# A change to a kernel

A Trainium2 kernel in raw Bass. Each change is traced through the code before it is run; then its result is given, and at the end why.

## The inputs

The reference program's inputs, by name, type and shape:

~~~text
x: float32 [32, 56, 256]
ctx_512: float32 [32, 1500, 64]
L0_xattn_Wq: float32 [2048, 256]
L0_xattn_w_kc_q: float32 [16, 128, 192]
L0_xattn_w_kc_kv: float32 [16, 128, 64]
L0_xattn_W_qr: float32 [16, 192, 64]
L0_xattn_W_kr: float32 [16, 64, 64]
L0_xattn_Wo: float32 [256, 2048]
L0_ffn_gate_weight: float32 [16, 256]
L0_ffn_expert_bias: float32 [16]
L0_ffn_gate_proj: float32 [16, 128, 256]
L0_ffn_up_proj: float32 [16, 128, 256]
L0_ffn_down_proj: float32 [16, 256, 128]
L0_ffn_shared_gate: float32 [128, 256]
L0_ffn_shared_up: float32 [128, 256]
L0_ffn_shared_down: float32 [256, 128]
L1_xattn_Wq: float32 [2048, 256]
L1_xattn_w_kc_q: float32 [16, 128, 192]
L1_xattn_w_kc_kv: float32 [16, 128, 64]
L1_xattn_W_qr: float32 [16, 192, 64]
L1_xattn_W_kr: float32 [16, 64, 64]
L1_xattn_Wo: float32 [256, 2048]
L1_ffn_gate_w: float32 [8, 256]
L1_ffn_w_up: float32 [704, 256]
L1_ffn_w_gate: float32 [704, 256]
L1_ffn_w_down: float32 [256, 704]
L1_ffn_up_A: float32 [8, 16, 256]
L1_ffn_up_B: float32 [8, 704, 16]
L1_ffn_gate_A: float32 [8, 16, 256]
L1_ffn_gate_B: float32 [8, 704, 16]
L1_ffn_down_A: float32 [8, 16, 704]
L1_ffn_down_B: float32 [8, 256, 16]
~~~

## The kernel

This version passes the check below. Parts that the changes do not touch are left out, as marked.

~~~python
from contextlib import ExitStack
import concourse.bass as bass
import numpy as np
from concourse import mybir
ALU = mybir.AluOpType
ACT = mybir.ActivationFunctionType
AX = mybir.AxisListType
F32 = mybir.dt.float32
F32R = mybir.dt.float32r
B, S, L, D = 32, 56, 1500, 256
H, HK, DC, DCQ, DR = 16, 128, 64, 192, 64
BG = 8
G = B // BG
NT = BG * S
NQ = H * S
HQ = NQ // 2
LT, LP = 12, 125
LB = L // 3
KT = D // 128
HALF = DCQ // 2
TQ = HQ // 4
NMAX = 8
NPAIR = H // 2
PAIR = 6
NPROB = 4
POOL_TILES, POOL_LAST = 11, 7
# ... lines 27 to 32 left out
ZP, ZC = 56, 8
RT = NT // 112
TR = NT // RT
NEG = -3.0e38
EPS = 1e-5
NB = G * BG
RANKS = 9
# ... lines 40 to 70 stand in the diff
    if layer == 0:
        for part in range(2):
            add("rope", 0, part)
    for part in range(2):
        add("rstd", 0, part)
    add("xsplit", 0)
    for n in range(SPLIT_AHEAD):
        add("wsplit", 0, n)
# ... lines 79 to 81 left out
    for g in range(G):
        first, old = BG * g, BG * g - 1
        if layer == 0:
            for n in range(H + 1):
# ... lines 86 to 116 left out
            for i in range(3):
                maximum(first + 1, i, (0, 1, PAIR)[i])
            add("query", g, NPAIR - 1, region=2)
            if g:
                add("attn", g - 1, 0, region=1)
            for c in range(3):
                add("smax", first, 3, c, region=(0, PAIR, 0)[c])
            if g:
                add("attn", g - 1, 1)
                add("attn", g - 1, 2)
            add("maxneg", first)
            maximum(first + 1, 3)
# ... lines 129 to 168 stand in the diff
            for t in range(LT):
                ahead = (j + 1, t + EARLY_MAX) if t + EARLY_MAX < LT else (j + 2, t + EARLY_MAX - LT)
                if layer == 0 and b == 0 and t == 0:
                    add("rotate", 2)
                    for part in range(2):
# ... lines 174 to 181 stand in the diff
                if last is not None:
                    add("mix", *last)
                    if last[1] == LT - 1:
                        add("context", last[0])
                last = (b, t)
                if t == 1 and j:
                    add("norm", b - 1, region=3)
                if j + 1 < BG and t == 9:
                    add("maxT", b + 1, region=3)
                if layer == 0 and t in (3, 4, 5) and b + 2 < NB:
                    add("keyT", b + 2, t - 3, region=3)
                if layer == 0 and t == LT - 1 and b + 2 < NB:
                    add("stash", b + 2)
                if ahead[0] < BG:
                    maximum(first + ahead[0], ahead[1])
# ... lines 197 to 223 left out
    for part in (0, 2, 1, 3):
        add("share", NB - 1, part)
    for piece in range(4):
# ... lines 227 to 231 left out
    elif step in (1, 2):
# ... lines 233 to 235 left out
    elif step in (4, 5):
# ... lines 237 to 239 left out
def moe_schedule():
    steps = []
    places = {"mean": 3, "var": 4, "route": 4, "cwT": 3}
    def add(kind, *key, region=None):
        steps.append((kind, key, places.get(kind, region)))
    def ahead(g, n):
# ... lines 246 to 282 left out
def ffn_schedule():
    steps = []
    places = {"mean": 1, "var": 1, "route": 1, "mask": 1, "lora": 1, "tokw": 0}
    def add(kind, *key, region=None):
        steps.append((kind, key, places.get(kind, region)))
# ... lines 288 to 296 left out
    first = {"mean": -3, "var": 0, "rstd1": 1, "route": 2, "rank1": 3, "mask": 4, "lora": 5}
# ... lines 298 to 309 left out
    def piece(name, g):
# ... lines 311 to 313 left out
        elif name in ("rstd0", "rstd1"):
# ... lines 315 to 318 left out
        elif name in ("rank0", "rank1"):
# ... lines 320 to 342 left out
class Regions:
    def __init__(self, steps, filled, drained):
        self.full, self.empty, self.at, self.before = filled, drained, {}, {}
        used = [0] * len(filled)
        meets = {PAIR: (PAIR, 4, 5), 4: (4, PAIR), 5: (5, PAIR)}
        for kind, key, region in steps:
# ... lines 349 to 357 left out
    def filled(self, kind, *key):
        r, n = self.at[kind, key]
        return self.full[r], n
# ... lines 361 to 363 left out
    def signal_filled(self, kind, *key):
        return self.full[self.at[kind, key][0]], 1
    def signal_drained(self, kind, *key):
        return self.empty[self.at[kind, key][0]], 1
# ... lines 368 to 382 left out
def build_program(nc, a, scratch, out):
    top = ExitStack()
    with top:
# ... lines 386 to 390 left out
        region = wide + single + [pair[:, 0, :], pair[:, 1, :], pair]
# ... lines 392 to 400 left out
        ones_row = sb("ones_row", [128, LP + 1], F32R)
        x_all = sb("x_all", [128, G, KT, NT])
        s_names = ["load", "setup_full", "setup_const", "setup_stored"] + [f"setup_{kind}_{n}" for kind in ("w1", "w2", "wvo") for n in range(2)] + [f"setup_copied_{i}" for i in range(2)]
        setup_sems = {n: top.enter_context(nc.semaphore(n)) for n in s_names}
        phase_names = (
            [f"filled_{i}" for i in range(7)] + [f"drained_{i}" for i in range(7)]
            + [f"ctx_loaded_{i}" for i in range(2)] + [f"expert_loaded_{i}" for i in range(E0 + 1)]
            + [f"head_loaded_{i}" for i in range(max(HSLOTS))] + [f"second_loaded_{i}" for i in range(HSLOTS[0])]
            + ["tables_loaded", "consts_loaded", "ffn_loaded", "shift_zeroed", "shift_loaded",
               "cen_half", "sq_half", "squared", "rstd", "normed", "x_high", "x_low",
               "rope_cos", "rope_sin", "rope_done", "keyh", "keys_twice_0", "keys_twice_1", "keys_twice_2",
               "keys_moved_0", "keys_moved_1", "keys_moved_2", "values_moved_0", "values_moved_1", "values_moved_2", "w_high", "w_low", "qcos", "qsin", "qrot", "qhigh",
               "maxneg", "premix", "mixed", "pool_sum", "dve_sum", "recip", "sums_packed", "packed_recip", "recip_stored", "recip_spread", "ctx_ready", "attn_half",
               "rank_step", "routed", "cw_zeroed", "cw_high", "e_high", "e_low", "gate_act", "hid_ready", "hid_high", "hid_low", "down_done",
               "ffn_high", "ffn_low", "lora_in", "lora_high", "lora_low", "tok_step", "tok_exp", "tokc", "gate_up", "gate_copied",
               "acc_done", "lora_z", "lora_done", "out_ready", "tokens_moved"])
        sems = {n: top.enter_context(nc.semaphore(n)) for n in phase_names}
        nums = [s.num for s in sems.values()]
        phase_range = range(min(nums), max(nums) + 1)
# ... lines 420 to 422 left out
        with nc.Block() as block:
            load = setup_sems["load"]
            @block.sync
            def _(sp):
                sp.dma_start(ident[:], a["ident"]).then_inc(load, 16)
                for dst, name in ((tie4, "tie4"), (tie8, "tie8"), (tie16, "tie16"), (bias0, "bias")):
                    src = a[name]
                    sp.dma_start(dst[:], src.broadcast_to([TR, src.shape[1]])).then_inc(load, 16)
                for g in range(G):
                    sp.dma_start(x_all[:, g, :, :], a["x"][g]).then_inc(load, 16)
                sp.wait_ge(load, 9 * 16)
            @block.vector
            def _(dve):
# ... lines 436 to 449 left out
        for layer in range(2):
# ... lines 451 to 454 left out
def merge_weights(nc, a, scratch, region, sems, sems_range, sb):
# ... lines 456 to 462 left out
    with ExitStack() as stack:
# ... lines 464 to 468 left out
             (0, "wvo"): sb("wvo_product0", [128, H // 2, D], stack=stack), (1, "wvo"): sb("wvo_product1", [128, H // 2, D], stack=stack)}
# ... lines 470 to 484 left out
        with nc.Block() as block:
            @block.sync
            def _(sp):
# ... lines 488 to 504 left out
            def _(pe):
# ... lines 506 to 530 left out
            def copies(eng, k, copy):
                for i, item in enumerate(items):
                    if i % 2 == k:
                        dst, (p, q), width = place(item)
                        src = banks[i % 8][p:q, 0:width]
# ... lines 536 to 538 left out
            def _(act):
                copies(act, 0, lambda dst, src: nc.scalar.activation(dst, src, ACT.Copy))
            @block.vector
            def _(dve):
                copies(dve, 1, nc.vector.tensor_copy)
        nc.all_engine_barrier(sems_to_clear=sems_range)
def attention(nc, layer, a, scratch, x_all, sems, phase_range, sb, stack, region, c):
    n = str(layer)
    def buf(name, shape, dt=F32):
        return sb(name + n, shape, dt, stack=stack)
# ... lines 549 to 552 left out
    NW, HSLOT = (H, NPAIR)[layer], HSLOTS[layer]
    wvo = buf("wvo", [128, H // 2, D])
# ... lines 555 to 564 left out
    w_in, w_low = split_in_place("w_low", [128, HSLOT, KT, width])
    w_high = buf("w_high", [128, HSLOT, KT, width], F32R)
    kv = buf("kv", [LP, 3, LT, DC])
    shift = buf("shift", [128, 2, HQ], F32R)
    ctx_raw = buf("ctx_raw", [128, 2, HQ])
    recip = buf("recip", [128, HQ])
    total = buf("total", [128, HQ])
    packed = buf("packed", [2 * ZP, ZC])
    packed_recip = buf("packed_recip", [2 * ZP, ZC])
    ctx_n = buf("ctx_n", [128, BG, HQ])
    maxpart = buf("maxpart", [TQ, 2, NMAX, 3])
    maxneg = buf("maxneg", [TQ, 2, DC])
    maxrow = buf("maxrow", [NMAX, 2, TQ], F32R)
    x_cen = buf("x_cen", [128, KT, NT])
    x_std = buf("x_std", [128, NT])
    x_rstd = x_std
    x_n = buf("x_n", [128, KT, NT])
    x_sq = x_n
# ... lines 583 to 592 stand in the diff
        qb = prob[0:HALF, 2:4, :].rearrange("p h (a b) -> p h a b", a=2)
        qr = sums[0:HALF, :, :].rearrange("p h (a b) -> p h a b", a=2)
    mix_acc = region[2]
    steps = attention_schedule(layer)
    R = Regions(steps, [sems[f"filled_{i}"] for i in range(7)], [sems[f"drained_{i}"] for i in range(7)])
    s = sems
    def rows_of(half):
        return slice(DC * half, DC * half + DC)
    def heads_made(g):
        return R.filled("qwide", g, H - 1) if layer == 0 else R.filled("query", g, NPAIR - 1)
    with nc.Block() as block:
        @block.sync
        def _(sp):
# ... lines 606 to 616 left out
            for kind, key, _ in steps:
# ... lines 618 to 643 left out
                if kind == "keyT":
                    b, third = key
                    cols = slice(third * LB, (third + 1) * LB)
# ... lines 647 to 700 left out
        def _(pe):
# ... lines 702 to 705 left out
            for kind, key, reg in steps:
# ... lines 707 to 714 left out
                elif kind == "var":
# ... lines 716 to 719 left out
                    mm.then_inc(*R.signal_filled(kind, *key))
                elif kind == "keyT":
# ... lines 722 to 725 left out
                    mm.then_inc(*R.signal_filled(kind, *key))
                elif kind == "qwide":
                    g, h = key
                    pe.wait_ge(s["w_low"], NW * g + h + 1)
                    pe.wait_ge(s["x_low"], g + 1)
                    for half in range(2):
                        cols = slice(half * HALF, (half + 1) * HALF)
# ... lines 733 to 735 left out
                    mm.then_inc(*R.signal_filled(kind, *key))
                elif kind == "query":
                    g, h = key
                    dst = acc[:, 0, 0:NT] if reg < 2 else acc[:, 0:NT]
                    if layer == 0:
                        if g and h == 0:
                            pe.wait_ge(s["mixed"], BG * g)
                        pe.wait_ge(s["qrot"], 2 * H * g + 4 * (h + 1))
                        for n_ in (2 * h, 2 * h + 1):
                            pe.wait_ge(s[f"second_loaded_{n_ % HSLOT}"], 16 * ((H * g + n_) // HSLOT + 1))
                        for part in range(2):
                            for half in range(2):
                                n_ = 2 * h + half
# ... lines 749 to 755 stand in the diff
                                               x_high[:, k, :], x_low[:, k, :], k == 0, k == KT - 1)
                    mm.then_inc(*R.signal_filled(kind, *key))
                elif kind == "smax":
                    b, t, third = key
                    if b % BG < 2:
                        pe.wait_ge(*R.drained("query", b // BG, 2 * t + 1))
                    if layer == 0:
                        pe.wait_ge(s[f"keys_twice_{third}"], 16 * (b + 1))
# ... lines 764 to 770 stand in the diff
                    b, = key
                    pe.wait_ge(s["maxneg"], b + 1)
                    pe.matmul(acc[0:DC, 0:TQ], maxneg[:, b % 2, :], c["ident"][0:TQ, 0:TQ], start=True, stop=True)\
                        .then_inc(*R.signal_filled(kind, *key))
                elif kind == "score":
                    b, t = key
                    if t == 0:
                        pe.wait_ge(*R.drained("query", b // BG, NPAIR - 1))
                        if layer == 0:
                            for third in range(3):
                                pe.wait_ge(s[f"keys_twice_{third}"], 16 * (b + 1))
                        else:
                            pe.wait_ge(s[f"keys_moved_{b % 3}"], 32 * (b // 3 + 1))
# ... lines 784 to 790 stand in the diff
                    for half in range(2):
                        mm = pe.matmul(acc[0:LP, half, 0:HQ], c["ones_row"][rows_of(half), 0:LP], shift[rows_of(half), b % 2, :],
                                       start=False, stop=True)
                    mm.then_inc(*R.signal_filled(kind, *key))
                elif kind == "mix":
# ... lines 796 to 798 left out
                    if t == 0 and b:
                        pe.wait_ge(s["mixed"], b)
                    if t == 0 and layer == 0 and b % BG == 0:
                        pe.wait_ge(*R.drained("query", b // BG, NPAIR - 1))
                    pe.wait_ge(*R.drained("score", b, t))
                    for half in range(2):
                        mm = pe.matmul(mix_acc[64 * half:64 * half + DC, 0:HQ], kv[:, b % 3, t, :],
                                       prob[:, (b * LT + t) % NPROB, half * HQ:(half + 1) * HQ], start=(t == 0), stop=(t == LT - 1))
# ... lines 807 to 813 stand in the diff
                    mm.then_inc(*R.signal_filled(kind, *key))
                elif kind == "attn":
                    g, piece = key
                    m = piece // 2
                    if piece == 0:
                        attn_acc = acc
                        pe.wait_ge(s["consts_loaded"], (48, 16)[layer])
                        pe.wait_ge(s["ctx_ready"], BG * (g + 1))
                    if piece == 1 and g == G - 1:
                        pe.wait_ge(s["ctx_ready"], NB + 1)
                    for i in range(piece % 2 * H // 4, (piece % 2 + 1) * H // 4):
                        mm = pe.matmul(attn_acc[:, m, 0:NT].rearrange("p (j s) -> p j s", j=BG), wvo[:, i, m * 128:(m + 1) * 128],
                                       ctx_n[:, :, i * S:(i + 1) * S], start=(i == 0), stop=(i == H // 2 - 1))
                    if piece == 1:
# ... lines 828 to 833 stand in the diff
                if reg is not None:
                    acc = region[reg]
                if kind == "var":
# ... lines 837 to 840 left out
                    nc.scalar.activation(x_std[:], acc[:, 0:NT], ACT.Sqrt, bias=c["eps"][:, 0:1]).then_inc(*R.signal_drained(kind, *key))
                elif kind == "xsplit":
# ... lines 843 to 846 left out
                    nc.scalar.activation(x_high[:], x_n[:], ACT.Copy).then_inc(s["x_high"], 1)
                elif kind == "wsplit":
                    g, h = key
                    act.wait_ge(s[f"head_loaded_{h % HSLOT}"], 16 * ((NW * g + h) // HSLOT + 1))
                    nc.scalar.activation(w_high[:, h % HSLOT, :, :], w_in[:, h % HSLOT, :, :], ACT.Copy).then_inc(s["w_high"], 1)
                elif kind == "keyT":
                    b, third = key
                    cols = slice(third * LB, (third + 1) * LB)
                    act.wait_ge(*R.filled(kind, *key))
                    if b >= 3:
                        act.wait_ge(s[f"keys_moved_{b % 3}"], 16 * (b // 3))
                    nc.scalar.activation(kparts[0:DC, b % 3, 0, cols], acc[0:DC, 0:LB], ACT.Copy).then_inc(s["keyh"], 1)
                elif kind == "query":
# ... lines 860 to 869 stand in the diff
                    if b >= 2:
                        act.wait_ge(s["shift_loaded"], 32 * (b - 1))
                    nc.scalar.activation(maxrow[:, b % 2, :], acc[0:NMAX, 0:TQ], ACT.Copy).then_inc(*R.signal_drained(kind, *key))
                elif kind == "score":
                    b, t = key
                    n_ = b * LT + t
                    act.wait_ge(*R.filled(kind, *key))
# ... lines 877 to 886 stand in the diff
                    b, = key
                    act.wait_ge(s["premix"], LT * (b + 1))
                    if b >= 2:
                        act.wait_ge(s["ctx_ready"], b - 1)
                    nc.scalar.activation(ctx_raw[:, b % 2, :], mix_acc[:, 0:HQ], ACT.Copy).then_inc(s["mixed"], 1)
                elif kind == "norm" and key[0] < NB - 1:
                    b, = key
                    act.wait_ge(*R.filled(kind, *key))
                    if b:
                        act.wait_ge(s["sums_packed"], 32 * b)
                    nc.scalar.activation(total[:], acc[:, 0:HQ], ACT.Copy).then_inc(*R.signal_drained(kind, *key))
        @block.gpsimd
        def _(pool):
            for kind, key, reg in steps:
                if kind == "wsplit":
                    g, h = key
                    pool.wait_ge(s["w_high"], NW * g + h + 1)
                    nc.gpsimd.tensor_tensor(w_low[:, h % HSLOT, :, :], w_in[:, h % HSLOT, :, :], w_high[:, h % HSLOT, :, :].bitcast(F32), ALU.subtract)\
                        .then_inc(s["w_low"], 1)
                elif kind == "rotate":
# ... lines 907 to 915 left out
                    nc.gpsimd.tensor_tensor(rope_s[:, :, hd:DC], r[:, :, 0:hd], sink[:, :, hd:DC], ALU.mult).then_inc(s["rope_sin"], 1)
                elif kind == "qrope":
                    g, h = key
# ... lines 919 to 925 stand in the diff
                    for half in range(2):
                        nc.gpsimd.tensor_tensor(qr[:, h % 4, half, :], qa[:, h % 2, half, :], qb[:, h % 2, 1 - half, :], ALU.add)\
# ... lines 928 to 943 stand in the diff
        def _(dve):
            V = nc.vector
            V.memset(shift[:].bitcast(F32), 0.0).then_inc(s["shift_zeroed"], 1)
            V.memset(maxneg[:], 0.0)
            for kind, key, reg in steps:
                if reg is not None:
                    acc = region[reg]
                if kind == "ropecos":
                    b, part = key
                    tiles = slice(part * LT // 2, (part + 1) * LT // 2)
# ... lines 954 to 959 left out
                elif kind == "rope":
# ... lines 961 to 964 left out
                    if b >= 3:
                        dve.wait_ge(s["premix"], LT * (b - 2))
                        dve.wait_ge(s[f"values_moved_{b % 3}"], 16 * (b // 3))
                    V.tensor_tensor(kv[:, b % 3, tiles, :], rope_c[:, tiles, :], rope_s[:, tiles, :], ALU.add).then_inc(s["rope_done"], 1)
                elif kind == "mean":
                    g, = key
                    dve.wait_ge(*R.filled(kind, *key))
                    for k in range(KT):
                        V.tensor_tensor(x_cen[:, k, :], x_all[:, g, k, :], acc[:, 0:NT], ALU.subtract)\
                            .then_inc(*(R.signal_drained(kind, *key) if k == KT - 1 else (s["cen_half"], 1)))
                elif kind == "square":
# ... lines 976 to 979 left out
                    dve.wait_ge(*(R.drained("mean", g) if k == KT - 1 else (s["cen_half"], g + 1)))
                    V.tensor_tensor(x_sq[:, k, :], x_cen[:, k, :], x_cen[:, k, :], ALU.mult).then_inc(s[("sq_half", "squared")[k]], 1)
                elif kind == "rstd":
                    g, part = key
                    cols = slice(part * NT // 2, (part + 1) * NT // 2)
                    dve.wait_ge(*R.drained("var", g))
                    V.reciprocal(x_rstd[:, cols], x_std[:, cols]).then_inc(s["rstd"], 1)
                    dve.wait_ge(s["rstd"], 2 * g + part + 1)
                    V.tensor_tensor(x_n[:, :, cols], x_cen[:, :, cols], x_rstd[:, cols].unsqueeze(1).broadcast_to([128, KT, NT // 2]), ALU.mult)\
                        .then_inc(s["normed"], 1)
                elif kind == "xsplit":
                    g, = key
                    dve.wait_ge(s["x_high"], g + 1)
                    V.tensor_tensor(x_low[:], x_n[:], x_high[:].bitcast(F32), ALU.subtract).then_inc(s["x_low"], 1)
                elif kind == "keyT":
                    b, third = key
                    cols = slice(third * LB, (third + 1) * LB)
                    dve.wait_ge(s["keyh"], 3 * b + third + 1)
                    V.tensor_tensor(kparts[0:DC, b % 3, 1, cols], acc[0:DC, 0:LB], kparts[0:DC, b % 3, 0, cols].bitcast(F32), ALU.subtract)\
                        .then_inc(*R.signal_drained(kind, *key))
                elif kind == "qrope":
                    g, h = key
                    src = region[h % 2][0:HALF, :, 0:NT]
                    dve.wait_ge(*R.filled("qwide", g, h))
                    if g == 0 and h == 0:
# ... lines 1005 to 1012 stand in the diff
                    V.tensor_tensor(qb[:, h % 2, :, :], src, sinq[:], ALU.mult).then_inc(*R.signal_drained("qwide", g, h))
                elif kind == "query":
                    g, h = key
# ... lines 1016 to 1023 stand in the diff
                    V.tensor_reduce(maxpart[:, b % 2, t:NMAX:4, third], acc[0:TQ, :, 0:LB], AX.X, ALU.max).then_inc(*R.signal_drained(kind, *key))
                elif kind == "maxneg":
                    b, = key
                    if b >= 2:
                        dve.wait_ge(*R.filled("maxT", b - 2))
                    for third in range(3):
                        dve.wait_ge(*R.drained("smax", b, 3, third))
# ... lines 1031 to 1059 stand in the diff
                    dve.wait_ge(s["sums_packed"], 32 * (b + 1))
                    if b:
                        dve.wait_ge(s["recip_stored"], 16 * b)
                    V.reciprocal(packed_recip[:], packed[:]).then_inc(s["packed_recip"], 1)
                elif kind == "share":
                    b, part = key
                    if b == NB - 1 and part == 0:
# ... lines 1067 to 1073 stand in the diff
                        dve.wait_ge(s["mixed"], NB)
                        V.tensor_tensor(ctx_n[:, b % BG, cols], ctx_raw[:, b % 2, cols], recip[:, cols], ALU.mult).then_inc(s["ctx_ready"], 1)
                    elif part < 2:
                        cols = slice(part * HQ // 2, (part + 1) * HQ // 2)
                        norms = region[R.at["norm", (b,)][0]]
                        V.reciprocal(recip[:, cols], norms[:, cols]).then_inc(*(R.signal_drained("norm", b) if part else (s["recip"], 1)))
                    else:
# ... lines 1081 to 1090 stand in the diff
    nc.all_engine_barrier(sems_to_clear=phase_range)
def experts(nc, a, out, x_all, sems, phase_range, sb, stack, region, c):
    def buf(name, shape, dt=F32):
        return sb("moe_" + name, shape, dt, stack=stack)
# ... lines 1095 to 1108 left out
    score, rt1, rt2, rt3, rt4, cw = (buf(name, [TR, RT, E0]) for name in ("score", "rt1", "rt2", "rt3", "rt4", "cw"))
# ... lines 1110 to 1117 left out
    steps = moe_schedule()
    R = Regions(steps, [sems[f"filled_{i}"] for i in range(7)], [sems[f"drained_{i}"] for i in range(7)])
    s = sems
    DOWN = (2, 5)
    with nc.Block() as block:
        @block.sync
        def _(sp):
# ... lines 1125 to 1128 left out
        def _(pe):
# ... lines 1130 to 1133 left out
            for kind, key, reg in steps:
# ... lines 1135 to 1158 left out
                elif kind == "gateup":
# ... lines 1160 to 1165 left out
                    for half in range(2):
                        for k in range(KT):
                            at = slice((half * KT + k) * I0, (half * KT + k + 1) * I0)
# ... lines 1169 to 1184 left out
                elif kind == "down":
# ... lines 1186 to 1190 left out
                    for m in range(KT):
                        at = slice(2 * D + m * 128, 2 * D + (m + 1) * 128)
# ... lines 1193 to 1196 left out
        def _(act):
# ... lines 1198 to 1243 left out
        def _(pool):
# ... lines 1245 to 1250 left out
        def _(dve):
# ... lines 1252 to 1278 left out
            for kind, key, reg in steps:
# ... lines 1280 to 1295 left out
                elif kind == "rstd":
                    g, part = key
                    cols = slice(part * NT // 2, (part + 1) * NT // 2)
# ... lines 1299 to 1378 left out
def lora_ffn(nc, a, out, x_all, sems, phase_range, sb, stack, region, c):
    def buf(name, shape, dt=F32):
        return sb("ffn_" + name, shape, dt, stack=stack)
# ... lines 1382 to 1402 left out
    score = buf("score", [TR, RT, E1])
# ... lines 1404 to 1425 left out
    for name, width in (("down", D), ("downA", 128)):
        w[name] = buf("w_" + name, [128, MT, width])
        src = a["f_" + name]
# ... lines 1429 to 1431 left out
    steps = ffn_schedule()
    R = Regions(steps, [sems[f"filled_{i}"] for i in range(7)], [sems[f"drained_{i}"] for i in range(7)])
# ... lines 1434 to 1437 left out
    with nc.Block() as block:
        @block.sync
        def _(sp):
# ... lines 1441 to 1448 left out
        def _(pe):
# ... lines 1450 to 1453 left out
            for kind, key, reg in steps:
# ... lines 1455 to 1504 left out
                elif kind == "gateup":
                    u, slot = key
                    g, m = divmod(u, MT)
                    M = rows_in(m)
                    cols = slice(m * 128, m * 128 + M)
# ... lines 1510 to 1522 left out
                elif kind == "down":
                    u, = key
                    g, m = divmod(u, MT)
                    M = rows_in(m)
# ... lines 1527 to 1549 left out
        def _(act):
            for kind, key, reg in steps:
# ... lines 1552 to 1588 left out
                elif kind == "gateup":
                    u, slot = key
                    M = rows_in(u % MT)
# ... lines 1592 to 1604 left out
        def _(pool):
            for kind, key, reg in steps:
# ... lines 1607 to 1611 left out
                elif kind == "gateup" and key[1] == 1:
                    u, _ = key
                    M = rows_in(u % MT)
# ... lines 1615 to 1620 left out
        def _(dve):
# ... lines 1622 to 1631 left out
            for kind, key, reg in steps:
# ... lines 1633 to 1648 left out
                elif kind == "rstd":
                    g, part = key
                    cols = slice(part * NT // 2, (part + 1) * NT // 2)
# ... lines 1652 to 1717 left out
                elif kind == "gateup":
                    u, slot = key
                    g, m = divmod(u, MT)
                    M = rows_in(m)
# ... lines 1722 to 1804 left out
~~~

## The check

Each version is built for the chip and then run in the instruction-level simulator with its race detector on. The run must end, and the outputs must be finite and agree with the reference within bounds. A version can fail by a data race, a semaphore race, a deadlock, NaN or inf, wrong values, a read of memory that it has not written, or a refusal by the build. The simulator fills memory that was never written with NaN and refuses most reads of bytes that still belong to an earlier tile.

## Change 1, to the kernel above

~~~diff
--- before.py
+++ after.py
@@ -40,31 +40,118 @@
 LAG = 2
 EARLY_MAX = 4
 HSLOTS = (4, 8)
+QSLOTS = (BG, BG + 2)
 SPLIT_AHEAD = 2
 def head_at(n):
     return n // 2 + n % 2 * NPAIR
-def pool_tiles(b):
-    return POOL_TILES if b % BG < BG - 1 else POOL_LAST
-def pool_sums(b):
-    return sum(pool_tiles(i) - 1 for i in range(b))
-def vector_sums(b):
-    return sum(LT - pool_tiles(i) for i in range(b))
-def attention_schedule(layer):
+def pool_tiles(layer, b):
+    ends = b % BG == BG - 1 if layer == 0 else b == NB - 1
+    return POOL_LAST if ends else POOL_TILES
+def pool_sums(layer, b):
+    return sum(pool_tiles(layer, i) - 1 for i in range(b))
+def vector_sums(layer, b):
+    return sum(LT - pool_tiles(layer, i) for i in range(b))
+def query_pieces(layer, g):
+    slots, out, j = QSLOTS[layer], [], 0
+    while j < BG:
+        at = (BG * g + j) % slots
+        n = min(BG - j, slots - at)
+        out.append((slice(j, j + n), slice(at, at + n)))
+        j += n
+    return out
+def rolling_schedule():
     steps = []
-    heads = (H, NPAIR)[layer]
     def add(kind, *key, region=None):
         steps.append((kind, key, region))
     def maximum(b, n, region=PAIR):
         add("smax", b, n % 4, n // 4, region=region)
     add("heads", 0)
     add("mean", 0, region=3)
-    if layer == 0:
-        add("rotate", 0)
-        for part in range(2):
-            add("ropecos", 0, part)
-    else:
-        add("fetch", 0)
-        add("fetch", 1)
+    add("fetch", 0)
+    add("fetch", 1)
+    for k in range(KT):
+        add("square", 0, k)
+    add("var", 0, region=3)
+    for part in range(2):
+        add("rstd", 0, part)
+    add("xsplit", 0)
+    for n in range(SPLIT_AHEAD):
+        add("wsplit", 0, n)
+    for p in range(NPAIR):
+        if p + SPLIT_AHEAD < NPAIR:
+            add("wsplit", 0, p + SPLIT_AHEAD)
+        add("query", 0, p, region=p % 2)
+        if p >= 4:
+            add("smax", 0, (p - 4) // 3, (p - 4) % 3, region=PAIR)
+    for n in range(4, 12):
+        add("smax", 0, n // 3, n % 3, region=(PAIR, 0, 0)[n % 3])
+    add("maxneg", 0)
+    for i in range(2):
+        maximum(1, i, (PAIR, 0)[i])
+    add("maxT", 0, region=3)
+    for i in range(2, 4):
+        maximum(1, i, (PAIR, 0)[i % 2])
+    for b in range(NB):
+        g, j = divmod(b, BG)
+        for t in range(LT):
+            ahead = (b + 1, t + EARLY_MAX) if t + EARLY_MAX < LT else (b + 2, t + EARLY_MAX - LT)
+            if t == 2 and b + 2 < NB:
+                add("fetch", b + 2)
+            add("score", b, t, region=t % 2)
+            if b + 1 < NB and t == 8:
+                add("maxneg", b + 1)
+            if t or b:
+                old = (b, t - 1) if t else (b - 1, LT - 1)
+                add("mix", *old)
+                if not t:
+                    add("context", b - 1)
+            if t == 1 and b:
+                add("norm", b - 1, region=3)
+            if b + 1 < NB and t == 9:
+                add("maxT", b + 1, region=3)
+            if g and j == 1 and t in (2, 3, 5, 6):
+                m, half = divmod((2, 3, 5, 6).index(t), 2)
+                add("project", g - 1, m, half, region=None if half else 3)
+            if g + 1 < G and j == BG - 3:
+                if t == 2:
+                    add("mean", g + 1, region=3)
+                if t in (3, 4):
+                    add("square", g + 1, t - 3)
+                if t == 5:
+                    add("var", g + 1, region=3)
+                if t in (7, 8):
+                    add("rstd", g + 1, t - 7)
+                if t == 10:
+                    add("xsplit", g + 1)
+            if g + 1 < G and j == BG - 2 and t < NPAIR:
+                add("query", g + 1, t, region=3)
+            if ahead[0] < NB:
+                maximum(*ahead)
+            if t == 8 and b:
+                add("spread", b - 1)
+            if t == 10 and b:
+                add("share", b - 1, 2)
+    add("mix", NB - 1, LT - 1)
+    add("context", NB - 1)
+    add("norm", NB - 1, region=3)
+    for part in (0, 2, 1, 3):
+        add("share", NB - 1, part)
+    for piece in range(4):
+        add("attn", G - 1, piece, region=None if piece else 1)
+    return steps
+def attention_schedule(layer):
+    if layer:
+        return rolling_schedule()
+    steps = []
+    def add(kind, *key, region=None):
+        steps.append((kind, key, region))
+    def maximum(b, n, region=PAIR):
+        add("smax", b, n % 4, n // 4, region=region)
+    add("heads", 0)
+    add("mean", 0, region=3)
+    add("rotate", 0)
+    for part in range(2):
+        add("ropecos", 0, part)
     for k in range(KT):
         add("square", 0, k)
     add("var", 0, region=3)
@@ -129,40 +216,6 @@
             add("maxT", first, region=3)
             if g:
                 add("attn", g - 1, 3)
-        else:
-            for p in range(NPAIR):
-                if p + SPLIT_AHEAD < NPAIR:
-                    add("wsplit", g, p + SPLIT_AHEAD)
-                add("query", g, p, region=p % 2)
-                if g and p == 0:
-                    add("mix", old, LT - 1)
-                    add("context", old)
-                if g and p == 1:
-                    add("norm", old, region=3)
-                if g and p == 6:
-                    add("spread", old)
-                if p >= 4:
-                    add("smax", first, (p - 4) // 3, (p - 4) % 3, region=PAIR)
-            for n in range(4, 9):
-                add("smax", first, n // 3, n % 3, region=(PAIR, 0, 0)[n % 3])
-                if g and n == 4:
-                    add("share", old, 2)
-                if g and n == 6:
-                    add("attn", g - 1, 0, region=1)
-            if g:
-                add("attn", g - 1, 1)
-            for c in range(3):
-                add("smax", first, 3, c, region=(PAIR, 0, 0)[c])
-            if g:
-                add("attn", g - 1, 2)
-            add("maxneg", first)
-            for i in range(2):
-                maximum(first + 1, i, (PAIR, 0)[i])
-            add("maxT", first, region=3)
-            if g:
-                add("attn", g - 1, 3)
-            for i in range(2, 4):
-                maximum(first + 1, i, (PAIR, 0)[i % 2])
         last = None
         for j in range(BG):
             b = first + j
@@ -174,8 +227,6 @@
                         add("ropecos", 2, part)
                 if layer == 0 and t == LT - 3 and b + 3 < NB:
                     add("rotate", b + 3)
-                if layer == 1 and t == 2 and b + 2 < NB:
-                    add("fetch", b + 2)
                 add("score", b, t, region=t % 2)
                 if j + 1 < BG and t == 8:
                     add("maxneg", b + 1)
@@ -583,10 +634,11 @@
     x_high = buf("x_high", [128, KT, NT], F32R)
     x_low = buf("x_low", [128, KT, NT], F32R)
     prob = buf("prob", [LP, NPROB, NQ])
-    sums = buf("sums", [LP, 4, NQ])
+    sums = buf("sums", [LP, (4, 3)[layer], NQ])
     sum_pool, sum_dve = sums[:, 0:2, :], sums[:, 2, :]
-    qhigh = buf("qhigh", [128, BG, HQ], F32R)
-    qlow = buf("qlow", [128, BG, HQ], F32R)
+    slots = QSLOTS[layer]
+    qhigh = buf("qhigh", [128, slots, HQ], F32R)
+    qlow = buf("qlow", [128, slots, HQ], F32R)
     kparts = buf("kparts", [128, 3, 2, L], F32R)
     if layer == 0:
         qa = prob[0:HALF, 0:2, :].rearrange("p h (a b) -> p h a b", a=2)
@@ -749,7 +801,7 @@
                                 mm = pe.matmul(dst[rows_of(half), :], w2[:, n_ % HSLOT, part, :], qr[:, n_ % 4, part, :],
                                                start=(part == 0), stop=(part == 1))
                     else:
-                        pe.wait_ge(s["w_low"], NW * g + h + 1)
+                        pe.wait_ge(s["w_low"], h + 1)
                         pe.wait_ge(s["x_low"], g + 1)
                         for k in range(KT):
                             mm = split_product(dst, w_high[:, h % HSLOT, k, :], w_low[:, h % HSLOT, k, :],
@@ -764,7 +816,7 @@
                     else:
                         pe.wait_ge(s[f"keys_moved_{b % 3}"], 32 * (b // 3 + 1))
                     for half in range(2):
-                        mm = pe.matmul(acc[0:TQ, half, 0:LB], qhigh[rows_of(half), b % BG, t * TQ:(t + 1) * TQ],
+                        mm = pe.matmul(acc[0:TQ, half, 0:LB], qhigh[rows_of(half), b % slots, t * TQ:(t + 1) * TQ],
                                        kparts[rows_of(half), b % 3, 0, third * LB:(third + 1) * LB], start=True, stop=True)
                     mm.then_inc(*R.signal_filled(kind, *key))
                 elif kind == "maxT":
@@ -784,7 +836,7 @@
                     cols = slice(t * LP, (t + 1) * LP)
                     for i, (part, q) in enumerate(((0, qhigh), (1, qhigh), (0, qlow))):
                         for half in range(2):
-                            pe.matmul(acc[0:LP, half, 0:HQ], kparts[rows_of(half), b % 3, part, cols], q[rows_of(half), b % BG, :],
+                            pe.matmul(acc[0:LP, half, 0:HQ], kparts[rows_of(half), b % 3, part, cols], q[rows_of(half), b % slots, :],
                                       start=(i == 0), stop=False)
                     if t == 0:
                         pe.wait_ge(s["shift_loaded"], 32 * (b + 1))
@@ -807,7 +859,7 @@
                     mm.then_inc(s["premix"], 1)
                 elif kind == "norm":
                     b, = key
-                    pe.wait_ge(s["dve_sum"], vector_sums(b + 1))
+                    pe.wait_ge(s["dve_sum"], vector_sums(layer, b + 1))
                     for half in range(2):
                         mm = pe.matmul(acc[64 * half:64 * half + DC, 0:HQ], c["ones"][0:LP, :],
                                        sum_dve[:, half * HQ:(half + 1) * HQ], start=True, stop=True)
@@ -828,6 +880,18 @@
                         mm.then_inc(s["attn_half"], 1)
                     if piece == 3:
                         mm.then_inc(*R.signal_filled("attn", g, 0))
+                elif kind == "project":
+                    g, m, half = key
+                    if half == 0:
+                        project_acc = acc
+                        if m == 0:
+                            pe.wait_ge(s["consts_loaded"], 16)
+                            pe.wait_ge(s["ctx_ready"], BG * (g + 1))
+                    for i in range(half * H // 4, (half + 1) * H // 4):
+                        mm = pe.matmul(project_acc[:, 0:NT].rearrange("p (j s) -> p j s", j=BG), wvo[:, i, m * 128:(m + 1) * 128],
+                                       ctx_n[:, :, i * S:(i + 1) * S], start=(i == 0), stop=(i == H // 2 - 1))
+                    if half == 1:
+                        mm.then_inc(*R.signal_filled("project", g, m, 0))
         @block.scalar
         def _(act):
             for kind, key, reg in steps:
@@ -860,10 +924,12 @@
                     g, h = key
                     src = acc[:, 0, 0:NT] if reg < 2 else acc[:, 0:NT]
                     if g and h == 0:
-                        act.wait_ge(*R.filled("score", BG * g - 1, LT - 1))
+                        act.wait_ge(*R.filled("score", BG * (g + 1) - 1 - slots, LT - 1))
                     act.wait_ge(*R.filled(kind, *key))
-                    nc.scalar.activation(qhigh[:, :, h * S:(h + 1) * S], src.rearrange("p (j s) -> p j s", j=BG), ACT.Copy)\
-                        .then_inc(s["qhigh"], 1)
+                    of_batch = src.rearrange("p (j s) -> p j s", j=BG)
+                    for made, at in query_pieces(layer, g):
+                        ins = nc.scalar.activation(qhigh[:, at, h * S:(h + 1) * S], of_batch[:, made, :], ACT.Copy)
+                    ins.then_inc(s["qhigh"], 1)
                 elif kind == "maxT":
                     b, = key
                     act.wait_ge(*R.filled(kind, *key))
@@ -877,10 +943,10 @@
                     if n_ >= NPROB:
                         act.wait_ge(s["premix"], n_ - NPROB + 1)
                         bo, to = divmod(n_ - NPROB, LT)
-                        if to < pool_tiles(bo):
-                            act.wait_ge(s["pool_sum"], pool_sums(bo) + max(1, to))
+                        if to < pool_tiles(layer, bo):
+                            act.wait_ge(s["pool_sum"], pool_sums(layer, bo) + max(1, to))
                         else:
-                            act.wait_ge(s["dve_sum"], vector_sums(bo) + max(1, to - pool_tiles(bo)))
+                            act.wait_ge(s["dve_sum"], vector_sums(layer, bo) + max(1, to - pool_tiles(layer, bo)))
                     nc.scalar.activation(prob[:, n_ % NPROB, :].rearrange("p (a b) -> p a b", a=2), acc[0:LP, :, 0:HQ], ACT.Exp)\
                         .then_inc(*R.signal_drained(kind, *key))
                 elif kind == "context":
@@ -919,7 +985,7 @@
                     pool.wait_ge(s["qcos"], H * g + h + 1)
                     pool.wait_ge(*R.drained("qwide", g, h))
                     if g and h == 0:
-                        pool.wait_ge(s["dve_sum"], vector_sums(BG * g))
+                        pool.wait_ge(s["dve_sum"], vector_sums(layer, BG * g))
                         pool.wait_ge(*R.filled("norm", BG * g - 1))
                     if h >= 4:
                         pool.wait_ge(*R.filled("query", g, h // 2 - 2))
@@ -928,16 +994,16 @@
                             .then_inc(s["qrot"], 1)
                 elif kind == "mix":
                     b, t = key
-                    if 1 <= t < pool_tiles(b):
+                    if 1 <= t < pool_tiles(layer, b):
                         pool.wait_ge(*R.drained("score", b, t))
                         n_ = b * LT + t
                         dst = sum_pool[:, b % 2, :]
                         if t == 1:
                             if b >= 2:
-                                pool.wait_ge(s["dve_sum"], vector_sums(b - 1))
+                                pool.wait_ge(s["dve_sum"], vector_sums(layer, b - 1))
                             first_in = prob[:, (n_ - 1) % NPROB, :]
                         else:
-                            pool.wait_ge(s["pool_sum"], pool_sums(b) + t - 1)
+                            pool.wait_ge(s["pool_sum"], pool_sums(layer, b) + t - 1)
                             first_in = dst
                         nc.gpsimd.tensor_tensor(dst, first_in, prob[:, n_ % NPROB, :], ALU.add).then_inc(s["pool_sum"], 1)
         @block.vector
@@ -1005,8 +1071,8 @@
                         dve.wait_ge(s["consts_loaded"], 32)
                     if g and h == 0:
                         dve.wait_ge(s["premix"], LT * BG * g)
-                        dve.wait_ge(s["pool_sum"], pool_sums(BG * g))
-                        dve.wait_ge(s["dve_sum"], vector_sums(BG * g))
+                        dve.wait_ge(s["pool_sum"], pool_sums(layer, BG * g))
+                        dve.wait_ge(s["dve_sum"], vector_sums(layer, BG * g))
                     if h >= 2:
                         dve.wait_ge(s["qrot"], 2 * (H * g + h - 1))
                     V.tensor_tensor(qa[:, h % 2, :, :], src, cosq[:], ALU.mult).then_inc(s["qcos"], 1)
@@ -1016,8 +1082,10 @@
                     cols = slice(h * S, (h + 1) * S)
                     src = acc[:, 0, 0:NT] if reg < 2 else acc[:, 0:NT]
                     dve.wait_ge(s["qhigh"], NPAIR * g + h + 1)
-                    V.tensor_tensor(qlow[:, :, cols], src.rearrange("p (j s) -> p j s", j=BG), qhigh[:, :, cols].bitcast(F32), ALU.subtract)\
-                        .then_inc(*R.signal_drained(kind, *key))
+                    of_batch = src.rearrange("p (j s) -> p j s", j=BG)
+                    for made, at in query_pieces(layer, g):
+                        ins = V.tensor_tensor(qlow[:, at, cols], of_batch[:, made, :], qhigh[:, at, cols].bitcast(F32), ALU.subtract)
+                    ins.then_inc(*R.signal_drained(kind, *key))
                 elif kind == "smax":
                     b, t, third = key
                     dve.wait_ge(*R.filled(kind, *key))
@@ -1031,29 +1099,29 @@
                     V.tensor_reduce(maxneg[:, b % 2, 0:NMAX], maxpart[:, b % 2, :, :], AX.X, ALU.max, negate=True).then_inc(s["maxneg"], 1)
                 elif kind == "mix":
                     b, t = key
-                    if t > pool_tiles(b):
+                    if t > pool_tiles(layer, b):
                         n_ = b * LT + t
                         dve.wait_ge(*R.drained("score", b, t))
                         dst = sum_dve
-                        if t == pool_tiles(b) + 1:
+                        if t == pool_tiles(layer, b) + 1:
                             if b:
                                 dve.wait_ge(*R.filled("norm", b - 1))
                             first_in = prob[:, (n_ - 1) % NPROB, :]
                         else:
-                            dve.wait_ge(s["dve_sum"], vector_sums(b) + t - pool_tiles(b) - 1)
+                            dve.wait_ge(s["dve_sum"], vector_sums(layer, b) + t - pool_tiles(layer, b) - 1)
                             first_in = dst
                         V.tensor_tensor(dst, first_in, prob[:, n_ % NPROB, :], ALU.add).then_inc(s["dve_sum"], 1)
                 elif kind == "context":
                     b, = key
                     other = sum_dve
-                    if vector_sums(b + 1) - vector_sums(b) == 1:
+                    if vector_sums(layer, b + 1) - vector_sums(layer, b) == 1:
                         dve.wait_ge(*R.drained("score", b, LT - 1))
                         if b:
                             dve.wait_ge(*R.filled("norm", b - 1))
                         other = prob[:, (b * LT + LT - 1) % NPROB, :]
                     else:
-                        dve.wait_ge(s["dve_sum"], vector_sums(b + 1) - 1)
-                    dve.wait_ge(s["pool_sum"], pool_sums(b + 1))
+                        dve.wait_ge(s["dve_sum"], vector_sums(layer, b + 1) - 1)
+                    dve.wait_ge(s["pool_sum"], pool_sums(layer, b + 1))
                     V.tensor_tensor(sum_dve, other, sum_pool[:, b % 2, :], ALU.add).then_inc(s["dve_sum"], 1)
                 elif kind == "spread":
                     b, = key
@@ -1067,7 +1135,7 @@
                         dve.wait_ge(*R.filled("norm", b))
                         dve.wait_ge(s["ctx_ready"], b)
                     if part == 2 and b % BG == 0 and b:
-                        dve.wait_ge(*R.filled("attn", b // BG - 1, 0))
+                        dve.wait_ge(*(R.filled("attn", b // BG - 1, 0) if layer == 0 else R.filled("project", b // BG - 1, 1, 0)))
                     if b == NB - 1 and part >= 2:
                         cols = slice((part - 2) * HQ // 2, (part - 1) * HQ // 2)
                         dve.wait_ge(*((s["recip"], 1) if part == 2 else R.drained("norm", b)))
@@ -1081,10 +1149,14 @@
                         dve.wait_ge(s["recip_spread"], 32 * (b + 1))
                         dve.wait_ge(s["mixed"], b + 1)
                         V.tensor_tensor(ctx_n[:, b % BG, :], ctx_raw[:, b % 2, :], recip[:], ALU.mult).then_inc(s["ctx_ready"], 1)
+                elif kind == "project" and key[2] == 1:
+                    g, m, _ = key
+                    dve.wait_ge(*R.filled("project", g, m, 0))
+                    V.tensor_tensor(x_all[:, g, m, :], region[3][:, 0:NT], x_all[:, g, m, :], ALU.add).then_inc(*R.signal_drained("project", g, m, 0))
                 elif kind == "attn" and key[1] == 3:
                     g, _ = key
                     acc = region[1]
-                    dve.wait_ge(s["attn_half"], g + 1)
+                    dve.wait_ge(s["attn_half"], (g, 0)[layer] + 1)
                     V.tensor_tensor(x_all[:, g, 0, :], acc[:, 0, 0:NT], x_all[:, g, 0, :], ALU.add)
                     dve.wait_ge(*R.filled("attn", g, 0))
                     V.tensor_tensor(x_all[:, g, 1, :], acc[:, 1, 0:NT], x_all[:, g, 1, :], ALU.add).then_inc(*R.signal_drained("attn", g, 0))
~~~

### Trace

1. Hunks in order.
   - QSLOTS=(8,10). `pool_tiles`, `pool_sums` and `vector_sums` take a layer; `query_pieces` is new; `rolling_schedule` serves layer 1.
   - The layer-1 branch and its fetch leave `attention_schedule`.
   - `sums` shrinks to 3 planes in layer 1; `qhigh`/`qlow` grow to 10 slots.
   - PE: `w_low` wait h+1, q index `b % slots`, norm count, and a new "project" in region 3.
   - ACT: query WAR wait and pieces, prob-reuse counts.
   - Pool: layer arguments.
   - DVE: layer arguments, qlow pieces, share wait, "project" add into `x_all`, `attn_half` count.

2. Slots. NB=32, G=4, slots=10. `query_pieces(1,g)`: g=0 gives made 0:8 at 0:8. g=1 starts at 8: made 0:2 at 8:10, made 2:8 at 0:6. g=2 starts at 6: 0:4 at 6:10, 4:8 at 0:4. g=3 starts at 4: 0:6 at 4:10, 6:8 at 0:2. Batch b always lands at b%10, matching the PE index. Source and destination shapes agree.

3. Do new queries overwrite live ones? Query g+1 is made in batch 8g+6, with 8g+6 and 8g+7 still needed. For g+1=1 these are slots 6 and 7, and the writes go to 8, 9, 0..5. The newest previous owner is batch 5 (slot 5). ACT waits for filled score of `BG*(g+1)-1-slots` = 16-1-10 = 5, tile 11. For group 3: 32-11=21; batches 22 and 23 hold slots 2 and 3, and the writes go to 4..9, 0, 1. Batch 21's slot 1 is the last one reused. PE completes matmuls in program order (the Trainium skill's TensorE page), so earlier smax and score reads are covered. DVE's qlow write follows `qhigh`, hence this wait too. Closed.

4. Two activations, with only the second incrementing. `ins.then_inc(s["qhigh"], 1)` sits on the second piece. The Trainium skill's PSUM page calls the ScalarE and VectorE queues strict FIFO, so the last completion stands for both pieces. DVE writes both qlow pieces only after qhigh; its drained increment is on its last instruction. The pieces write disjoint slots and do not read each other.

5. Are new queries read too early? At b=6, t=0..7 emit query(1,0..7); t=8..11 emit smax(8,0..3, third 0). PE waits for `R.drained("query", 1, 2*t+1)`, i.e. 1,3,5,7, all earlier in the schedule. Batches 8 and 9 both have `b % BG < 2`. Score(8,0) waits for query(1,7) drained. Closed.

6. Maximum coverage. Batch 0: p=4..7 gives (0,0),(0,1),(0,2),(1,0), and n=4..11 gives the other eight. Batch 1 gets n=0..3 up front and 4..11 at b=0, t=0..7. At any b, t=8..11 start b+2. `maxneg(b+1)` at t=8 follows n=11 at t=7. `maxpart[b%2]` is rewritten at t=8 by smax(b+2), after DVE read it for maxneg(b) one batch before. For b=31 `ahead[0] < NB` stops all. Keys: fetch(b+2) at t=2 precedes smax(b+2) at t=8, including across groups; smax waits for `keys_moved` at 32*(b//3+1).

7. Region 3 users. In a plain batch: norm(b-1) at t=1, maxT(b+1) at t=9. In j=1: project starts at 2 and 5, ending at 3 and 6. In j=5: mean at 2, var at 5. In j=6: queries 0..7, with norm between query 0 and query 1. No other region-3 user falls between two project halves, so start at i=0 and stop at i=7 form one undisturbed group. Half 1 has region None and signals under `("project", g, m, 0)`, the registered key. DVE reads `region[3][:, 0:NT]` and signals drained under that key. The query in region 3 takes `acc[:,0:NT]`, a 448-column one-bank output.

8. Project data. For group 0 it starts at b=9, t=2; PE waits for `ctx_ready` 8. share(7,2) sits at b=8, t=10, earlier on DVE. share(8,2), which overwrites ctx_n slot 0, sits at b=9, t=10 and waits for project(0,1,0) filled. No cycle: PE's wait needs only older DVE work. The i ranges are 0..3 and 4..7. x_all[:, 0, m] was read by mean(0) long before, and DVE itself waited for that fill.

9. Last group. attn(3, 0..3) comes once, so `attn_half` is 1, matching `(g,0)[1]+1`. `ctx_ready` reaches NB+1 through the split shares as before. Region 1 was last used by score(31,11).

10. Sums. Layer-1 pool_tiles is 11 for b<31 and 7 for b=31. Vector sums per batch are 1, finally 5: mix t=8..11 makes 4 and context 1. Pool sums are 10, finally 6. The prob reuse for to=11 waits for `vector_sums(bo)+1`, which is context(bo). Context(bo) is at bo+1, t=0, before score(bo+1,3) needs it. Its wait for norm(bo-1) is on PE work from the batch before. No loop. Plane 3 of `sums` served only `qr`, which is built in layer 0 alone.

11. Normalisation. x(g+1): mean t=2, square 3 and 4, var 5, rstd 7 and 8, xsplit 10 in j=5; queries start in the next batch. Are x_high and x_low still read by PE? ACT had waited for query(g,7) filled to make qhigh, so its later x_high write is ordered. DVE's x_low write follows qhigh for the same query. x_sq shares x_n, whose ACT reader finished before DVE passed `x_high`. x_std is rewritten after PE's var, which depends on later DVE work than the old rstd.

12. Weights. wsplit exists only for g=0, and HSLOT is 8 = NPAIR, so `w_high` and `w_low` keep all pairs if nothing reloads them. The name `split_in_place` suggests that w_low shares w_in's bytes, so a reload by sync would spoil them. The sync lines for heads are left out. The new schedule adds only `add("heads", 0)`, while the count `(NW*g+h)//HSLOT+1` belonged to reloads in the old one. Whether those reloads hang on "heads" or on "query" is not printed; this stays the residual risk.

13. Space. Growth is 2*2*448*4 = 7168 bytes minus 896*4 = 3584, so 3584 per partition. The visible layer-1 buffers come to roughly 186 KB (w slots taken as 128 wide), and the left-out ones prevent an exact total. The visible part leaves room under the roughly 208 KiB that the Trainium skill's SBUF page allows.

14. Deadlock over norm, spread and share. norm(b-1) at t=1, spread at 8 and share at 10 use the order of the former in-group form. context(b) on ACT needs `ctx_ready` b-1, given in the batch before. Final shares 0,2,1,3 are unchanged.

15. Forecast. The riskiest new access is the ring rewrite of `qhigh` while two batches are live; the wait for score(8g-3, 11) closes it. No printed line fails; the unseen weight reload is the main doubt. The version should pass.

Verdict before the run: it passes the check (chance of passing: 78 in 100).

### Result

The version passed the check. It also gave the right result on a Trainium2 chip.

## Why change 1 passed

A near version deadlocked:

~~~text
DeadlockException: Deadlock detected!
simulate(): machine quiescent with 14 timeline(s) still parked — deadlock:
  Core 0: PE waits for ACT, ACT waits for PE.
  Core 0: PE is stuck at I-23459 (Matmult, kernel.py:857): drained_0 (Sem119) is 71 and must be >= 72. ACT I-28779 (Activation, kernel.py:950) would add 1, but comes 3 instructions after I-28774, where ACT is stuck; 160 more instructions would add to it.
  Core 0: ACT is stuck at I-28774 (EventSemaphore, just before kernel.py:938): filled_3 (Sem115) is 32 and must be >= 34. PE I-23501 (Matmult, kernel.py:864) would add 1, but comes 32 instructions after I-23459, where PE is stuck; 63 more instructions would add to it.
[cut]
~~~

From that version to this one (the hunks that bear on the fault; one other is left out):

~~~diff
--- before.py
+++ after.py
@@ -892,5 +892,5 @@
                                        ctx_n[:, :, i * S:(i + 1) * S], start=(i == 0), stop=(i == H // 2 - 1))
                     if half == 1:
-                        mm.then_inc(s["projected"], 1)
+                        mm.then_inc(*R.signal_filled("project", g, m, 0))
         @block.scalar
         def _(act):
@@ -1136,5 +1136,5 @@
                         dve.wait_ge(s["ctx_ready"], b)
                     if part == 2 and b % BG == 0 and b:
-                        dve.wait_ge(*(R.filled("attn", b // BG - 1, 0) if layer == 0 else (s["projected"], 2 * (b // BG))))
+                        dve.wait_ge(*(R.filled("attn", b // BG - 1, 0) if layer == 0 else R.filled("project", b // BG - 1, 1, 0)))
                     if b == NB - 1 and part >= 2:
                         cols = slice((part - 2) * HQ // 2, (part - 1) * HQ // 2)
@@ -1152,5 +1152,5 @@
                 elif kind == "project" and key[2] == 1:
                     g, m, _ = key
-                    dve.wait_ge(s["projected"], 2 * g + m + 1)
+                    dve.wait_ge(*R.filled("project", g, m, 0))
                     V.tensor_tensor(x_all[:, g, m, :], region[3][:, 0:NT], x_all[:, g, m, :], ALU.add).then_inc(*R.signal_drained("project", g, m, 0))
                 elif kind == "attn" and key[1] == 3:
~~~

`rolling_schedule` gives each `project` half 0 region 3, so `Regions` counts one fill and one drain of region 3 per m. Every later region-3 wait includes these fills. The line that keeps the count right is `mm.then_inc(*R.signal_filled("project", g, m, 0))`.

The near version incremented `s["projected"]` there instead. Its DVE waits matched that semaphore and `drained_3` was still signalled, but `filled_3` missed two fills per group.

Fills of region 3 in this schedule:
- Prologue: 3 (mean, var, maxT(0)).
- Batch 0: 1, total 4. Batches 1 to 4: 2 each, total 12.
- Batch 5: 4, total 16. Batch 6: 10, total 26.
- Batches 7 and 8: 2 each, total 30.
- Batch 9: norm(8) makes 31, the two projects 33, maxT(10) 34.

Without the projects maxT(10) brings only 32. That is the message: `filled_3` "is 32 and must be >= 34", so ACT likely stands at maxT(10).

Region 0 has 12 uses before batch 0 and 6 scores per batch, so score(9, 8) drains number 71 and score(9, 10) number 72. ACT reaches score(9, 10) only after maxT(10). PE, likely at mix(9, 10), waits for 72, and the norm fill behind it is never issued.

The trace in hindsight. The forecast was right. Step 7 decided it: it found half 1 signalling "under `("project", g, m, 0)`, the registered key". It did not count `filled_3` or say that a separate semaphore would starve later region-3 waits. Step 3 closes the ring rewrite: the awaited scores are batches 5, 13 and 21, tile 11.



Step 12 rested on left-out sync lines and on a guess from the name `split_in_place`; the passing run settles it for these inputs. Step 13 had no full total, and the build settles the space. Step 4 draws completion from a FIFO queue, which goes beyond the page's words; the race detector raised nothing, and the chip gave the right result.

To carry over. When a change adds a user of a shared region whose waits are counted from a schedule, check that each registered use increments that region's own filled and drained semaphores exactly once, and count up to the next wait on the region.
